# A change to a kernel

A Trainium2 kernel in raw Bass. Each change is traced through the code before it is run; then its result is given, and at the end why.

## The inputs

From the reference program:

~~~python
kernel_name = 'mk_decoder_postln_d4_seqx_r8_7cb74f'
~~~

The reference program's inputs, by name, type and shape:

~~~text
x: float32 [4, 256, 128]
ctx_768: float32 [4, 1601, 96]
mask_BxS2_bf1: bool [4, 1601]
L0_attn_WQ: float32 [128, 128]
L0_attn_WK: float32 [128, 128]
L0_attn_WV: float32 [128, 128]
L0_xattn_Wq: float32 [128, 128]
L0_xattn_Wk: float32 [96, 128]
L0_xattn_Wv: float32 [96, 128]
L0_xattn_Wo: float32 [128, 128]
L0_ffn_Ws1: float32 [128, 64]
L0_ffn_Ws2: float32 [64, 128]
L0_ffn_W1: float32 [8, 128, 64]
L0_ffn_W2: float32 [8, 64, 128]
L0_ffn_Wr: float32 [128, 8]
L1_attn_Wq: float32 [128, 128]
L1_attn_Wk: float32 [128, 128]
L1_attn_Wv: float32 [128, 128]
L1_attn_g_scale: float32 []
L1_xattn_Wq: float32 [128, 128]
L1_xattn_bq: float32 [128]
L1_xattn_Wk: float32 [96, 128]
L1_xattn_bk: float32 [128]
L1_xattn_Wv: float32 [96, 128]
L1_xattn_bv: float32 [128]
L1_ffn_router_prob: float32 [4, 256, 4]
L1_ffn_norm_w: float32 [128]
L1_ffn_norm_b: float32 [128]
L1_ffn_q_w: float32 [128, 128]
L1_ffn_q_b: float32 [128]
L1_ffn_k_w: float32 [128, 128]
L1_ffn_k_b: float32 [128]
L1_ffn_v_w: float32 [128, 128]
L1_ffn_v_b: float32 [128]
L1_ffn_o_w: float32 [128, 128]
L1_ffn_o_b: float32 [128]
L2_attn_Wq: float32 [128, 128]
L2_attn_Wk: float32 [128, 128]
L2_attn_Wv: float32 [128, 128]
L2_attn_Wo: float32 [128, 128]
L2_attn_bo: float32 [128]
L2_attn_gamma: float32 [128]
L2_attn_beta: float32 [128]
L2_xattn_Wq: float32 [128, 128]
L2_xattn_bq: float32 [128]
L2_xattn_Wk: float32 [96, 128]
L2_xattn_bk: float32 [128]
L2_xattn_Wv: float32 [96, 128]
L2_xattn_bv: float32 [128]
L2_xattn_W1: float32 [128, 256]
L2_xattn_b1: float32 [256]
L2_xattn_W2: float32 [256, 128]
L2_xattn_b2: float32 [128]
L2_ffn_gate_w: float32 [8, 128]
L2_ffn_gate_b: float32 [8]
L2_ffn_up_w: float32 [8, 408, 128]
L2_ffn_up_b: float32 [8, 408]
L2_ffn_gp_w: float32 [8, 408, 128]
L2_ffn_gp_b: float32 [8, 408]
L2_ffn_down_w: float32 [8, 128, 408]
L2_ffn_down_b: float32 [8, 128]
L3_attn_in_proj_w: float32 [4, 384, 128]
L3_attn_in_proj_b: float32 [4, 384]
L3_attn_out_proj_w: float32 [4, 128, 128]
L3_attn_out_proj_b: float32 [4, 128]
L3_attn_ffn1_w: float32 [4, 512, 128]
L3_attn_ffn1_b: float32 [4, 512]
L3_attn_ffn2_w: float32 [4, 128, 512]
L3_attn_ffn2_b: float32 [4, 128]
L3_attn_ln1_w: float32 [4, 128]
L3_attn_ln1_b: float32 [4, 128]
L3_attn_ln2_w: float32 [4, 128]
L3_attn_ln2_b: float32 [4, 128]
L3_attn_final_w: float32 [128]
L3_attn_final_b: float32 [128]
L3_xattn_Wq: float32 [128, 1024]
L3_xattn_Wk: float32 [96, 1024]
L3_xattn_Wv: float32 [96, 1024]
L3_xattn_Wo: float32 [1024, 128]
L3_xattn_bo: float32 [128]
L3_ffn_weight_q: int8 [128, 128]
L3_ffn_weight_scale: float32 [128]
L3_ffn_bias: float32 [128]
~~~

## The kernel

This version passes the check below. Parts that the changes do not touch are left out, as marked.

~~~python
from contextlib import ExitStack
import numpy as np
import concourse.bass as bass
from concourse import mybir
F32 = mybir.dt.float32
F32R = mybir.dt.float32r
BF16 = mybir.dt.bfloat16
I8 = mybir.dt.int8
U8 = mybir.dt.uint8
I32 = mybir.dt.int32
ALU = mybir.AluOpType
ACT = mybir.ActivationFunctionType
AX = mybir.AxisListType
NB, T, D = 4, 256, 128
# ... lines 15 to 21 stand in the diff
LN_EPS = 1e-5
CH = [0, 400, 800, 1199]
CHN = 402
KC, KW = [0, 400, 800, 1199], [400, 400, 399, 402]
KT0 = [128 * k for k in range(12)] + [NKEY - 128]
# ... lines 27 to 29 left out
CROSS = (1, 7)
# ... lines 31 to 37 left out
def layer_columns():
    lay = []
    def add(**kw):
        off, got = 0, {}
        for k, n in kw.items():
            got[k] = (off, n)
            off += n
# ... lines 45 to 51 stand in the diff
    add(q=512, k=512, v=128, o=128, qv=4, kv=4, lo=2, nw=1, nb=1, mt=256, mr=256, vb=128, ob=128, seln=128, seld=128)
    add(q=128, k=128, v=128, o=128, bo=128, ga=128, be=128)
    add(q=512, k=128, v=128, qv=4, lo=2, tail=1, ts=1024, kb=1, w1=256, b1=2, w2=256, b2=128, seln=128, seld=128)
    for _ in range(2):
        add(gp=NE // 2 * FE, up=NE // 2 * FE, dn=NE // 2 * 4 * 128, gb=16, ub=16, gw=8, gwb=8, idx=16)
    for L in CAUSAL:
        own = dict(ts=1024, tq=1024, kc=256, qc=256, sl=4, cma=128, cm2=128, lo=1) if L == L3A else {}
        own.update(dict(fw=128, fb=128, qt=1024, kt=8 * CD) if L == 13 else {})
        add(q=128, k=128, v=128, o=128, qb=1, kb=1, f1=512, f2=512, f1b=4, l1w=1, l1b=1, l2w=1, l2b=1, vb=128, ob=128, f2b=128,
            seln=128, seld=128, **own)
    add(bo=128, ta=16 * CD, v=1024, o=2048, tail=1)
    add(ws=128, bi=128)
# ... lines 64 to 98 left out
class Dry:
    def matmul(self, *a, **k):
        return self
    def transpose(self, *a, **k):
        return self
    def activation(self, *a, **k):
        return self
    def copy(self, *a, **k):
        return self
    def tensor_copy(self, *a, **k):
        return self
    def tensor_scalar(self, *a, **k):
        return self
    def tensor_tensor(self, *a, **k):
        return self
    def scalar_tensor_tensor(self, *a, **k):
        return self
# ... lines 116 to 125 left out
    def memset(self, *a, **k):
        return self
    def affine_select(self, *a, **k):
        return self
    def dma_start(self, *a, **k):
        return self
    def then_inc(self, *a):
        return self
# ... lines 134 to 137 left out
class Lane:
    def __init__(self, name, eng, book):
        self.name, self.eng, self.book = name, eng, book
        self.made, self.at, self.known, self.latest = 0, -1, {}, None
# ... lines 142 to 145 left out
    def sig(self, kind, *key):
        book, by = self.book, 16 if self.name == "sync" else 1
        self.made += 1
        self.latest = (kind, *key)
        if by == 16:
            kind = "_".join([kind, *map(str, dma_place(kind, *key))])
        kind = SHARED.get(kind, kind)
        if book.counting:
            owner, total = book.total.get(kind, (self.name, 0))
            assert owner == self.name and self.latest not in book.value, self.latest
            book.total[kind] = (owner, total + by)
            lane = kind if by == 16 else self.name
            book.value[self.latest] = (kind, total + by, lane, self.made, self.at)
            return None, by
        return book.sems[kind], by
    def tick(self):
        return self.sig(self.name + "_step", self.made)
    def wait_ge(self, kind, *key):
        book = self.book
        if book.counting:
            return
        name, value, lane, place, at = book.value[(kind, *key)]
        assert at <= self.at, (kind, key, book.order[self.at])
        if self.known.get(lane, 0) < place:
            self.known[lane] = place
            self.eng.wait_ge(book.sems[name], value)
class Plan:
# ... lines 173 to 175 left out
    def go(self, n, *a):
        self.order.append((n, a))
    def pop(self, n=1):
        for _ in range(n):
            for _ in range(NB):
                c = self.chains[self.turn % NB]
                self.turn += 1
                if c:
                    self.order.append(c.pop(0))
                    break
    def append(self, b, steps, rest):
        if not self.chains[b]:
            self.ripe[b], self.age[b] = self.slot + rest, self.slot
        self.chains[b] += steps
# ... lines 190 to 223 left out
def chain(L, b):
    ln = [("ln", (L, b, 0))]
    xt = [("xt", (L, b))]
    if L == 0:
        return xt + [("qk0", (b,)), ("v0", (b,)), ("s0", (b,)), ("t0", (b,)), ("av0", (b,))] + ln
    if L == 2:
        c = xt + [("r2", (b,)), ("h2", (b, 0)), ("top", (L, b)), ("sq", (b, 0)), ("h2", (b, 1)), ("eg2", (b,)), ("prob2", (b,))]
        for k in range(1, 5):
            c += [("sq", (b, k)), ("g2", (b, k))] + ([("h2", (b, k + 1))] if k < 4 else [])
        return c + [("out2", (b,))] + ln
    if L == 4:
        c = [("ctx", (L, b))] + xt + [("q4", (b,))]
        c += [("k4", (b, i)) for i in range(4)] + [("v4", (b, i)) for i in range(4)]
        for i in range(2):
            c += [("s4", (b, i))] + [("t4", (b, i, j)) for j in range(4)]
            c += [("av4", (b, i))]
        return c + ln
    if L == 6:
        return xt + [("q6", (b,)), ("k6", (b,)), ("v6", (b,)), ("t6", (b,)), ("c6", (b,)), ("a6", (b,)),
                     ("out6", (b,)), ("ln", (L, b, 0)), ("aff6", (b,)), ("ln", (L, b, 1))]
    if L == L3F:
        return [("rs", (L3X, b, 0)), ("ln", (L3X, b, 0)), ("quant", (b, 0)), ("quant", (b, 1)), ("t16", (b,)), ("out16", (b,)),
                ("rs", (L, b, 0)), ("ln", (L, b, 0)), ("store", (b,))]
def before_heads(L, b):
    xt, vv = [("xt", (L, b))], [("vv", (L, b))]
    if L == 3:
        return xt + vv + [("rows3", (b,)), ("norm3", (b,)), ("root3", (b,)), ("turn3", (b,))]
    return [("st", (L, b)), ("ln", (L, b, 0))] + xt + vv
def behind_heads(L, b):
    if L == 3:
        return [("ov", (L, b)), ("on3", (b,)), ("ln", (L, b, 0))]
    if L == 5:
        return [("ov", (L, b)), ("out5", (b,)), ("ln", (L, b, 1))]
    if L == 1:
        return [("ov", (L, b)), ("out1", (b,)), ("ln", (L, b, 0))]
    if L == 7:
        return [("ov", (L, b)), ("w17", (b,)), ("out7", (b,)), ("ln", (L, b, 0))]
    c = [("ov", (L, b)), ("out10", (L, b)), ("ln", (L, b, 1)), ("xt2", (L, b)), ("f1", (L, b, 0)), ("f1", (L, b, 1)),
         ("f2", (L, b))]
    if L == 13:
        c += [("ln", (L, b, 2)), ("aff13", (b,)), ("ln", (L, b, 3))]
    return c
def cross_ahead(L):
    steps = [("tables", (L,))] + ([("mask", (0,))] if L == 1 else []) + [("kp", (L, 0, j)) for j in range(4)]
    steps += [("sp", (L, 0, g, j)) for g in range(2) for j in range(4)]
# ... lines 269 to 281 stand in the diff
        if i < 16:
            p.go("qp", *units[i])
    def values(b):
        for j in range(4):
            if b < NB:
                p.go("vx", L, b, j)
# ... lines 288 to 343 stand in the diff
            if b + 1 < NB:
                p.go("xt", L, b + 1)
            mask(b + 1)
# ... lines 347 to 354 stand in the diff
    def project(i):
        if i < 16:
            p.go("pj", *units[i])
    def most(i):
        if i < 16:
            p.go("ms", *units[i], 0)
            p.go("ms", *units[i], 1)
    def weigh(i, k):
        if i >= 0:
            p.go("as", *units[i], k)
# ... lines 365 to 372 left out
    for i in range(17):
# ... lines 374 to 383 left out
        if i:
            _, b, g = units[i - 1]
# ... lines 386 to 391 left out
def narrow_heads(p, layers):
    units = [(L, b, g) for L in layers for b in range(NB) for g in range(4)]
    n = len(units)
    loaded, later = [L for L in layers if L <= L3A + 1], []
    def halves(i):
        L, b, _ = units[i]
# ... lines 398 to 412 left out
    def most(i, h):
        if i < n:
            p.go("mc", *units[i], h)
# ... lines 416 to 448 left out
    L = L3X
    units = [(b, q) for b in range(NB) for q in range(8)]
# ... lines 451 to 459 left out
    def most(i, j):
        if i < 32:
            p.go("mx15", *units[i], j)
# ... lines 463 to 465 left out
    def weigh(i, ks):
        for k in ks:
            p.go("av15", *units[i], k)
        if NKT - 1 in ks:
            p.go("oc15", *units[i])
# ... lines 471 to 534 left out
    for _ in range(8):
# ... lines 536 to 556 left out
    for _ in range(4):
# ... lines 558 to 595 left out
CU = [(L, b, g) for L in CROSS for b in range(NB) for g in range(4)]
SU = [(5, b, g) for b in range(NB) for g in range(4)]
NU = [(L, b, g) for L in NARROW for b in range(NB) for g in range(4)]
XU = [(b, q) for b in range(NB) for q in range(8)]
X_TO_Z = [(5, 0), (13, 2)] + [(L, n) for L in CAUSAL for n in (0, 1)]
Z_TO_Z = [(6, 0)]
BANKS = {"sc": ("C", 1), "ss": ("S", 1), "sc15": ("S4", 1), "mx": ("D", 1), "mx15": ("M", 2), "av": ("A", 1), "as": ("A", 1), "aw": ("A", 1), "mc": ("S", 1), "se": ("S", 1),
         "av15": ("A", 1), "s4": ("S", 1)}
BANKS.update({n: ("M", 1) for n in (
# ... lines 605 to 611 stand in the diff
         "k4": "k4_copied", "v4": "v4_copied", "s4": "exp4", "s4b": "exp4", "s4c": "exp4", "t4": "p4_copied", "av4": "sum_out4",
         "q6": "exp_q6", "k6": "exp_k6", "v6": "v6_copied", "t6": "t6_copied", "c6": "c6_copied", "a6": "a6_copied",
         "gate": "exp_gate", "ex": "product", "down": "acc", "f1": "hidden", "f2": "x2", "tab": "table", "qp15": "q_split",
         "mx15": "chunk_max15", "mr15": "q_max15", "v15": "values15", "out15": "acc15", "t16": "q16_copied", "sc": "p", "ss": "p_self",
# ... lines 616 to 639 left out
def decoder(nc, A, out):
    order = make_order()
    book = Signals(order)
    with ExitStack() as ctx:
        def sb(name, cols, dt=F32, rows=128):
            return ctx.enter_context(nc.sbuf_tensor(name, [rows, cols], dt))
        def ps(name, cols):
            return ctx.enter_context(nc.psum_tensor(name, [128, cols], F32))
        bank_tile = ps("banks", 7 * 512)
# ... lines 649 to 656 stand in the diff
        xT_, z_, xb_, sm_ = [[sb(f"{n}{b}", c) for b in range(NB)] for n, c in (("xT", T), ("z", T), ("xb", T), ("sm", 192))]
        ctxs = [sb(f"ctx{i}", NKEY) for i in range(2)]
        ks = [sb(f"ks{i}", NKEY, F32R) for i in range(4)]
        Vb = [sb(f"V{i}", NKT * 16 * 9) for i in range(2)]
        Vs = [sb(f"Vs{i}", 288) for i in range(NB)]
        P = sb("P", 4096)
        k_high, k_low = ks[3], sb("k_low", NKEY, F32R)
        qbd = [sb(f"qbd{i}", 1024, F32R) for i in range(3)]
# ... lines 665 to 678 stand in the diff
        On_, rden_ = [sb(f"On{i}", T) for i in range(NB)], sb("rden", T)
        tmp = [sb(f"tmp{b}", 1792) for b in range(NB)]
        tiles = {"S": ((3, 4), (5, 6)), "M": ((0,), (1,), (2,)), "S4": ((3,), (4,), (5,), (6,)), "C": ((0,), (1,), (2,)),
                 "D": ((3, 4), (5, 6)), "E": ((3,), (4,), (5,), (6,)), "A": ((7,),)}
        tile_of, users_before, turn, user = {}, {}, dict.fromkeys(tiles, 0), {}
        def assign(n, a, pool, i, key):
            of = tiles[pool][turn[pool] % len(tiles[pool])]
            turn[pool] += 1
# ... lines 687 to 693 stand in the diff
                    continue
                pool, many = banks(n, a)
                if pool == "A":
# ... lines 697 to 705 left out
        def W(L, name, rows=128):
            o, n = LAY[L][name]
            o += COLUMN_OF[L]
            return wslot[SLOT_OF[L]][0:rows, o:o + n]
# ... lines 710 to 712 left out
            return ap.rearrange("p (t d) -> p t d", t=2)
        def wide(ap):
# ... lines 715 to 721 stand in the diff
        def narrow_unit(L, b, g):
            u = NU.index((L, b, g))
            return u, ks[u % 3][:, 0:4 * T], ks[u % 3][:, 4 * T:5 * T]
# ... lines 725 to 727 left out
        def mask_in(b):
            return tmp[b] if b else O_[1]
        def v_cross(b):
            return Vb[b % 2][:, :].rearrange("p (k h e) -> p k h e", k=NKT, h=16)
        def v_self(L, b):
# ... lines 733 to 740 stand in the diff
        def p_narrow(u):
            return P[:, 2048 * (u % 2):2048 * (u % 2) + 2048].rearrange("p (r n) -> p r n", r=4)
# ... lines 743 to 758 left out
        def tensor(T_):
            pe = T_.eng
            def bank(n, *a, i=0):
                for done in users_before[(n, *a, i)]:
                    T_.wait_ge(*done)
                return tile_of[(n, *a, i)]
# ... lines 765 to 774 left out
            for n, a in T_.steps():
# ... lines 776 to 814 left out
                elif n == "av0":
                    b, = a
                    T_.wait_ge("p0_copied", b)
                    T_.wait_ge("v0_copied", b)
# ... lines 819 to 827 left out
                elif n == "sp":
                    L, b, g, j = a
                    T_.wait_ge("tables", L)
                    T_.wait_ge("keys_low", L, b, 3)
# ... lines 832 to 838 stand in the diff
                elif n == "qp":
                    L, b, g = a
                    x, m = source(L, b), bank(n, *a)
                    pe.matmul(m[:, 0:T], W(L, "q")[:, 128 * g:128 * g + 128], x, start=True, stop=True).then_inc(
                        *T_.sig("qp_mm", *a))
                elif n == "mx":
# ... lines 845 to 856 stand in the diff
                    if n == "mr":
                        mxt = Mx[CU.index(a) % 2]
                        T_.wait_ge("row_max", *a)
                    elif n == "ml":
                        mxt = Mx5[SU.index(a) % 2]
                        T_.wait_ge("head_max", *a, 1)
                    else:
# ... lines 864 to 885 stand in the diff
                        av = bank(n, *a)
# ... lines 887 to 893 stand in the diff
                    L, b, j = a
                    T_.wait_ge("w", L)
# ... lines 896 to 977 left out
                elif n == "sl":
                    L, b, g = a
                    hi, lo = split_qk(L, b)
# ... lines 981 to 983 left out
                    mk, mq = m[:, 0:256], m[:, 256:512]
# ... lines 985 to 991 left out
                elif n == "mc":
                    L, b, g, h = a
                    u, kk, qq = narrow_unit(L, b, g)
# ... lines 995 to 1231 left out
                elif n == "mx15":
# ... lines 1233 to 1235 left out
                    qq, kh = qbd[XU.index((b, q)) % 3], last_keys(b)[0]
                    for i in range(2):
                        s0 = CH[2 * (j % 2) + i]
# ... lines 1239 to 1267 left out
                elif n == "av15":
# ... lines 1269 to 1271 left out
                    if k == 0:
                        T_.wait_ge("values15", b, q, 3)
                        av = bank(n, *a)
# ... lines 1275 to 1300 left out
        def scalar(S):
            act = S.eng
            for n, a in S.steps():
                if n in ("xt", "xt2"):
# ... lines 1305 to 1308 left out
                    if L == 5 or L in CAUSAL:
                        S.wait_ge("w", L)
                        sc, bi = ("nw", "nb") if L == 5 else ("l1w", "l1b") if n == "xt" else ("l2w", "l2b")
# ... lines 1312 to 1315 left out
                elif n == "qk0":
                    S.wait_ge("qk0_mm", *a)
                    act.copy(tmp[a[0]][:, 0:512], tile_of[(n, *a, 0)]).then_inc(*S.sig("qk0_copied", *a))
                elif n == "v0":
                    S.wait_ge("v0_mm", *a)
                    act.copy(tmp[a[0]][:, 512:768], tile_of[(n, *a, 0)][:, 0:256]).then_inc(*S.sig("v0_copied", *a))
# ... lines 1322 to 1328 left out
                elif n == "t0":
                    S.wait_ge("t0_mm", *a)
                    act.copy(tmp[a[0]][:, 0:512], tile_of[(n, *a, 0)]).then_inc(*S.sig("p0_copied", *a))
                elif n == "kp":
# ... lines 1333 to 1336 left out
                    act.copy(k_high[:, KC[j]:KC[j] + KW[j]], tile_of[(n, *a, 0)][:, 0:KW[j]]).then_inc(*S.sig("keys_high", *a))
                elif n == "sp":
                    L, b, g, j = a
                    c, kk, _ = cross_unit(L, b, g)
# ... lines 1341 to 1347 stand in the diff
                    L, b, g = a
                    c = CU.index(a)
                    col, m = W(L, "qv")[:, g:g + 1], tile_of[(n, *a, 0)]
                    S.wait_ge("w", L)
                    S.wait_ge("qp_mm", *a)
                    if c:
                        S.wait_ge("q_slots", *CU[c - 1])
# ... lines 1355 to 1368 stand in the diff
                    S.wait_ge("vx_mm", *a)
                    if b >= 2:
                        S.wait_ge("av_mm", L, b - 2, 3, NKT - 1)
                    dst = v_cross(b)[:, k0:k0 + w, :, 0:8]
                    src = m[:, 0:128 * w].rearrange("p (k h e) -> p k h e", k=w, h=16)
                    if j == 3:
                        S.wait_ge("w", L)
                        act.activation(dst, src, ACT.Identity, scale=W(L, "tail")).then_inc(*S.sig("values", *a))
                    else:
                        act.activation(dst, src, ACT.Copy, scale=1.0).then_inc(*S.sig("values", *a))
                elif n == "oc":
                    L, b, g = a
                    S.wait_ge("av_mm", L, b, g, NKT - 1)
                    if b >= 2:
                        S.wait_ge("ov_mm", L, b - 2)
                    act.copy(O_[b % 2][:, 256 * g:256 * g + 256], a_tile[:, 0:256]).then_inc(*S.sig("o_part", *a))
# ... lines 1385 to 1408 left out
                elif n == "turn3":
                    S.wait_ge("turn3_mm", *a)
                    act.copy(tmp[a[0]][:, 512:1024], tile_of[(n, *a, 0)]).then_inc(*S.sig("qk3", *a))
                elif n == "vv":
# ... lines 1413 to 1417 left out
                    act.activation(v_self(L, b)[:, :, :, 0:d],
                                   tile_of[(n, *a, 0)][:, 0:256].rearrange("p (k h e) -> p k h e", k=2, h=H),
                                   ACT.Copy, scale=1.0).then_inc(*S.sig("values_self", *a))
                elif n == "turn":
                    L, j = a
                    if L == L3A and j == 1:
                        S.wait_ge("slopes")
                        act.copy(P[:, 0:1024].bitcast(F32R), P[:, 1024:2048]).then_inc(*S.sig("consts"))
                elif n == "kq":
                    L, b = a
                    hi = split_qk(L, b)[0]
                    if b >= 2:
                        S.wait_ge("sl_mm", L, b - 2, 3)
# ... lines 1431 to 1437 stand in the diff
                    else:
                        S.wait_ge("kq_mm", *a)
                        m = tile_of[(n, *a, 0)]
                        act.activation(hi[:, 0:256], m[:, 0:256], ACT.Identity, bias=W(L, "qb"))
                        act.activation(hi[:, 256:512], m[:, 256:512], ACT.Identity, bias=W(L, "kb")).then_inc(
# ... lines 1443 to 1475 left out
                elif n == "ml":
                    s, kk, qq = self_unit(*a)
# ... lines 1478 to 1504 left out
                elif n == "k4":
                    b, j = a
                    S.wait_ge("k4_mm", *a)
                    lo, hi = (1200 - CH[3], CHN) if j == 3 else (0, 400)
# ... lines 1509 to 1517 left out
                elif n == "s4":
# ... lines 1519 to 1524 left out
                    for j in range(4):
                        lo, w = (1, 401) if j == 3 else (0, 400)
# ... lines 1527 to 1651 left out
        def vector(V):
            dve = V.eng
            def own():
                V.wait_ge(*V.latest)
# ... lines 1656 to 1672 left out
            for n, a in V.steps():
# ... lines 1674 to 1697 left out
                elif n == "s0":
# ... lines 1699 to 1701 left out
                    sc = tmp[b][:, 768:1280]
# ... lines 1703 to 1705 left out
                    dve.tensor_reduce(sm_[b][:, 20:22], v2(sc), AX.X, ALU.max, negate=True).then_inc(*V.sig("max0", b))
# ... lines 1707 to 1715 left out
                elif n == "tables":
                    L, = a
                    V.wait_ge("w", L)
                    V.wait_ge("q_zeros", 1)
                    if L == 7:
                        V.wait_ge("sl_mm", 3, 3, 3)
                    last = dve.tensor_copy(qbd[2][:, :], W(L, "ts"))
                    if L == 1:
                        last = dve.tensor_copy(turn_mask, W(L, "tm"))
                    last.then_inc(*V.sig("tables", L))
                elif n == "mask":
                    b, = a
                    V.wait_ge("mask", b)
# ... lines 1729 to 1736 stand in the diff
                    V.wait_ge("keys_high", *a)
                    if b:
                        V.wait_ge("sp_mm", L, b - 1, 3, 3)
                    dve.scalar_tensor_tensor(k_low[:, KC[j]:KC[j] + KW[j]], k_high[:, KC[j]:KC[j] + KW[j]].bitcast(F32), -1.0,
                                             tile_of[(n, *a, 0)][:, 0:KW[j]], ALU.mult, ALU.add).then_inc(*V.sig("keys_low", *a))
                elif n == "qp":
# ... lines 1743 to 1752 stand in the diff
                    at = 16 * h + 4 * qt + j
                    V.wait_ge("mx_mm", *a)
                    dve.tensor_reduce(part[c % 2][:, at:at + 9:8].unsqueeze(2),
# ... lines 1756 to 1765 stand in the diff
                    V.wait_ge("m_zeros")
                    if c >= 2:
                        V.wait_ge("mr_mm", *CU[c - 2])
# ... lines 1769 to 1879 left out
                elif n == "root3":
# ... lines 1881 to 1887 left out
                    dve.tensor_tensor(rows.rearrange("p (h d) -> p h d", d=8), rows.rearrange("p (h d) -> p h d", d=8),
                                      rs.unsqueeze(2).to_broadcast([128, 64, 8]), ALU.mult).then_inc(*V.sig("rows3_normed", b))
# ... lines 1890 to 1894 left out
                elif n == "turn":
                    L, j = a
                    if L == 3 and j == 2:
# ... lines 1898 to 1904 stand in the diff
                        if L == L3A:
                            V.wait_ge("av_mm", 7, 3, 3, NKT - 1)
                            for g in range(4):
                                last = dve.tensor_scalar(P[:, 1024 + T * g:1024 + T * g + T], W(L, "qc"), W(L, "sl")[:, g:g + 1], None,
# ... lines 1909 to 1922 left out
                        dve.scalar_tensor_tensor(ks[3][:, T:5 * T], P[:, 0:1024], W(L, "lo"), P[:, 1024:2048], ALU.mult,
                                                 ALU.add).then_inc(*V.sig("turn", L))
                elif n == "kq":
                    L, b = a
                    hi, lo = split_qk(L, b)
# ... lines 1928 to 1933 left out
                        dve.scalar_tensor_tensor(lo[:, 256:512], m[:, 256:512], W(L, "kb"), hi[:, 256:512].bitcast(F32), ALU.add,
                                                 ALU.subtract).then_inc(*V.sig("kq_low", *a))
# ... lines 1936 to 1945 left out
                elif n == "sl":
                    u, kk, qq = narrow_unit(*a)
# ... lines 1948 to 1955 left out
                elif n == "ma":
                    u, kk, qq = narrow_unit(*a)
                    V.wait_ge("mt_mm", *a)
                    dve.tensor_tensor(qq, tile_of[("mt", *a, 0)][:, 0:T], qq.bitcast(F32), ALU.add).then_inc(*V.sig("q_max_narrow", *a))
                elif n == "pk":
                    L, b, g = a
                    s, kk, qq = self_unit(*a)
# ... lines 1963 to 1967 left out
                    dve.scalar_tensor_tensor(kk[:, 0:T], h[:, 0:256], W(L, "lo")[:, 1:2], t[:, 0:256], ALU.mult, ALU.add).then_inc(
                        *V.sig("k_self", *a))
                    dve.scalar_tensor_tensor(t[:, 256:512], h[:, 256:512], W(L, "lo")[:, 0:1], t[:, 256:512], ALU.mult,
                                             ALU.add).then_inc(*V.tick())
# ... lines 1972 to 2005 left out
                    dve.tensor_tensor(z, z, W(5, "mr"), ALU.mult).then_inc(*V.tick())
# ... lines 2007 to 2151 left out
                elif n == "split":
                    b, j = a
                    kh, kl = last_keys(b)
                    s0, w = KC[j], KW[j]
# ... lines 2156 to 2166 left out
                elif n == "mx15":
                    b, q, j = a
                    v = XU.index((b, q))
                    for i in range(2):
                        at = 4 * (j // 2) + 2 * (j % 2) + i
# ... lines 2172 to 2188 left out
                        dve.scalar_tensor_tensor(total15(v), p_last(v, k), W(L3X, "tail"), total15(v), ALU.mult, ALU.add).then_inc(
                            *V.sig("sums15", b, q))
# ... lines 2191 to 2203 left out
                elif n == "quant" and a[1] == 0:
                    b, _ = a
                    s, qz = sm_[b], tmp[b][:, 0:256]
                    am, sc, ri = s[:, 26:28], s[:, 28:30], s[:, 30:32]
# ... lines 2208 to 2213 left out
                elif n == "quant":
                    b, _ = a
# ... lines 2216 to 2224 left out
                elif n == "out16":
                    b, = a
                    sc, m, z = sm_[b][:, 28:30], tile_of[(n, b, 0)], z_[b][:, :]
# ... lines 2228 to 2237 left out
        def gpsimd(G):
            pool = G.eng
            def base(b, bias, *done):
                pool.tensor_tensor(v2(xb_[b][:, :]), v2(xrow(b)), wide(bias), ALU.add).then_inc(*done)
# ... lines 2242 to 2248 stand in the diff
                        last = pool.memset(q[:, :], 0.0)
                    last.then_inc(*G.sig("m_zeros"))
                elif n == "ones":
                    L, = a
# ... lines 2253 to 2255 left out
                    for i in range(2):
                        pool.memset(v_cross(i)[:, :, :, 8:9], 1.0).then_inc(*G.tick())
                        G.wait_ge(*G.latest)
                        pool.memset(v_cross(i)[0:63, NKT - 1, :, 8:9], 0.0).then_inc(*G.sig("v_ones", L, i))
# ... lines 2260 to 2327 left out
        def sync(Y):
            sp = Y.eng
            for n, a in Y.steps():
# ... lines 2331 to 2335 left out
                elif n == "load":
                    L, = a
                    for b in range(NB):
# ... lines 2339 to 2345 left out
                        elif L in BEHIND_LAYER:
                            Y.wait_ge("x", BEHIND_LAYER[L], b)
                    o, w = COLUMN_OF[L], LAY[L]["_n"]
                    sp.dma_start(wslot[SLOT_OF[L]][:, o:o + w], A[f"w{L}"]).then_inc(*Y.sig("w", L))
                elif n == "ctx":
                    L, b = a
                    if L == L3X and b >= 2:
                        Y.wait_ge("v15_mm", b - 2, 7, 3)
                        Y.wait_ge("keys15", b - 2, 3)
                    elif L == 4 and b >= 2:
                        Y.wait_ge("v4_mm", b - 2, 3)
                    elif L in CROSS and b >= 2:
                        Y.wait_ge("kp_mm", L, b - 2, 3)
                        Y.wait_ge("vx_mm", L, b - 2, 3)
                    elif L == 4:
                        Y.wait_ge("x", 1, b + 2)
                    elif L == 7:
                        Y.wait_ge("v4_mm", b + 2, 3)
                        for i in range(0 if b else NB):
                            Y.wait_ge("x", 5, i)
                    elif L == L3X:
                        Y.wait_ge("x", 7, b + 2)
                        for i in range(NB if b else 0):
                            Y.wait_ge("x", 13, i)
                    sp.dma_start(ctxs[b % 2][0:CR, :], A["ctx"][b]).then_inc(*Y.sig("ctx", L, b))
# ... lines 2371 to 2377 stand in the diff
                    sp.dma_start(out[b].rearrange("(t p) d -> p t d", p=128), v2(xrow(b))).then_inc(*Y.sig("stored", b))
            Y.wait_ge("stored", NB - 1)
# ... lines 2380 to 2382 left out
        for kind in book.total:
            book.sems[kind] = ctx.enter_context(nc.semaphore("s_" + kind))
        block = ctx.enter_context(nc.Block())
        @block.tensor
        def _(eng):
            tensor(Lane("tensor", eng, book))
        @block.scalar
        def _(eng):
            scalar(Lane("scalar", eng, book))
        @block.vector
        def _(eng):
            vector(Lane("vector", eng, book))
        @block.gpsimd
        def _(eng):
            gpsimd(Lane("gpsimd", eng, book))
        @block.sync
        def _(eng):
            sync(Lane("sync", eng, book))
def pack_inputs(I):
    f = np.float32
    I = {k: np.asarray(v) for k, v in I.items()}
    A = {}
    A["x"] = np.ascontiguousarray(I["x"])
    ctx = np.zeros((NB, CR, NKEY), f)
    ctx[:, 0:CD] = I["ctx_768"].transpose(0, 2, 1)
    ctx[:, CD + 1] = 1.0
    A["ctx"] = ctx
# ... lines 2410 to 2416 stand in the diff
    A["wq8"] = np.ascontiguousarray(I["L3_ffn_weight_q"].T).view(np.int32)
    Ws = [np.zeros((128, LAY[i]["_n"]), f) for i in range(NLAYER)]
    def put(L, name, a, rows=None):
        o, n = LAY[L][name]
        a = np.asarray(a)
        Ws[L][0:a.shape[0], o:o + a.shape[1]] = a
    def spread(w, d, which):
        R, _ = slots(d)
        G = 128 // R
        o = np.zeros((w.shape[0], 512), f)
        for h in range(128 // d):
            c = (h // G) * 128 + (h % G) * R + 1
            for s in range(3):
                o[:, c + s * d:c + s * d + d] = w[:, h * d:h * d + d]
        return o
    def blocks(d, rows, value=1.0):
        R, _ = slots(d)
# ... lines 2434 to 2440 left out
    def lows(d):
        R, _ = slots(d)
# ... lines 2443 to 2466 left out
    tail = np.ones((128, 1), f)
# ... lines 2468 to 2492 left out
    def cross(L, p, bq=None, bk=None, bv=None, mask=False):
# ... lines 2494 to 2496 left out
        row = np.zeros((1, 512), f) if bq is None else spread(bq[None, :], 8, 0)
        if mask:
            row = row + blocks(8, [31])
        put(L, "qv", vec(row))
        put(L, "lo", lows(8))
        put(L, "tail", tail)
        put(L, "ts", turns((0, 1), (2,)))
        kb = np.zeros((128, 1), f)
# ... lines 2505 to 2513 stand in the diff
    put(2, "s1", I["L0_ffn_Ws1"])
    put(2, "w1", I["L0_ffn_W1"].transpose(1, 0, 2).reshape(128, 512))
# ... lines 2516 to 2562 left out
        L, e = 8 + k, slice(4 * k, 4 * k + 4)
# ... lines 2564 to 2573 left out
    qc, sl = np.zeros((128, T), f), np.zeros((128, 4), f)
# ... lines 2575 to 2591 left out
        L = L3A + l
# ... lines 2593 to 2641 left out
~~~

## The check

Each version is built for the chip and then run in the instruction-level simulator with its race detector on. The run must end, and the outputs must be finite and agree with the reference within bounds. A version can fail by a data race, a semaphore race, a deadlock, NaN or inf, wrong values, a read of memory that it has not written, or a refusal by the build. The simulator fills memory that was never written with NaN and refuses most reads of bytes that still belong to an earlier tile. The race detector takes semaphore waits and drains, with what follows from them, as order. Queue order serves between TensorE's matmuls and transposes, except in the row-tile case below; on another engine it does not order a compute instruction's write after an earlier compute instruction's read, whatever the distance. It also counts as data races, when nothing orders them, two engines on one PSUM bank and 32-partition quadrant, reads included; two matmuls from different row tiles of one tiling mode into one bank and quadrant; and two Pool instructions in which different Q7 cores both read or both write the same 16 partitions, the cores being counted from each operand's start partition. A wait on an engine's compute instruction covers its earlier compute instructions. Most reads of SBUF or PSUM bytes last written under another tensor's name are refused, padding included.

## Change 1, to the kernel above

~~~diff
--- before.py
+++ after.py
@@ -15,7 +15,6 @@
 NKEY, CD = 1601, 96
 CR = CD + 2
 NKT = 13
-KPAIRS = 7
 MW = 401
 BIG = float(2.0 ** 100)
 C8 = 8 ** -0.5
@@ -45,7 +44,7 @@
         got["_n"] = off
         lay.append(got)
     add(q=128, k=128, v=128, band=512)
-    add(q=512, k=128, v=128, o=128, qv=4, lo=2, tail=1, ts=1024, kb=1, tm=128, seln=128, seld=128)
+    add(q=512, k=128, v=128, o=128, qv=4, lo=2, tail=1, ts=1024, kb=1, tm=512, seln=128, seld=128)
     add(s1=64, w1=512, s2=128, w2=512, r=8, idx=16)
     add(wq=128, wk=128, v=128, g=1, ts=1024, tq=1024, kc=256, seln=128, seld=128)
     add(q=128, k=128, v=128, qb=1)
@@ -269,13 +268,13 @@
     return steps + [("vx", (L, 0, j)) for j in range(4)]
 def cross_layer(p, L):
     units = [(L, b, g) for b in range(NB) for g in range(4)]
-    chunks = [(qt, j) for qt in range(2) for j in range(4)]
+    chunks = [(h, qt, j) for h in range(2) for qt in range(2) for j in range(4)]
     def keys(b, j0, n):
         for j in range(j0, j0 + n):
             if b < NB:
                 p.go("kp", L, b, j)
-    def spread(i):
-        for j in range(4):
+    def spread(i, j0, n):
+        for j in range(j0, j0 + n):
             if i < 16:
                 p.go("sp", *units[i], j)
     def queries(i):
@@ -288,56 +287,56 @@
     def mask(b):
         if L == 1 and b < NB:
             p.go("mask", b)
-    def most(i, h):
+    def most(i):
         if i < 16:
-            p.go("mx", *units[i], h, *todo[h].pop(0))
-    def weigh(i, k):
-        if k >= 0:
+            p.go("mx", *units[i], *todo.pop(0))
+    def weigh(i, *tiles):
+        for k in tiles:
             p.go("av", *units[i], k)
-        elif k < -1 and i:
-            _, b, g = units[i - 1]
-            p.go("av", L, b, g, NKT + 1 + k)
-            if k == -2:
-                p.go("oc", L, b, g)
-                if g == 3 and L == 1:
-                    p.append(b, behind_heads(1, b) + chain(2, b) + before_heads(3, b), 1)
-                elif g == 3:
-                    p.append(b, behind_heads(L, b), 1)
+    def heads_done(i):
+        _, b, g = units[i]
+        p.go("oc", L, b, g)
+        if g == 3 and L == 1:
+            p.append(b, behind_heads(1, b) + chain(2, b) + before_heads(3, b), 1)
+        elif g == 3:
+            p.append(b, behind_heads(L, b), 1)
     p.go("ctx", L, 1)
     for after in (2, 3, 4, 5) if L == 1 else (8,):
         weights(p, after)
     p.go("xt", L, 0)
     queries(0)
-    queries(1)
-    todo = [list(chunks), list(chunks)]
-    for _ in range(8):
-        most(0, 0)
-        most(0, 1)
+    todo = list(chunks)
+    for _ in range(16):
+        most(0)
     p.go("mr", *units[0])
     p.go("mq", *units[0])
+    queries(1)
     for i, (_, b, g) in enumerate(units):
-        todo = [list(chunks), list(chunks)]
-        for half in range(14):
-            k, own = half // 2, half % 2
-            weigh(i, half - 3)
-            most(i + 1, 1 - own)
-            p.go("sc", L, b, g, k, 2 * own)
-            p.go("sc", L, b, g, k, 2 * own + 1)
-            if half in (4, 9):
-                most(i + 1, own)
-            if half % 2 == 0 and L == 1:
+        todo = list(chunks)
+        for k in range(0, NKT, 2):
+            for n in range(4 if k < 12 else 2):
+                p.go("sc", L, b, g, k + n // 2, n % 2)
+                if n < 2 and k < 12 or n == 2 and k % 4 != 2:
+                    most(i + 1)
+            if k:
+                weigh(i, k - 2, k - 1)
+            if k == 8:
+                most(i + 1)
+            if L == 1:
                 p.deal(False)
         p.deal(False)
         if i == 14 and L == 1:
             p.go("turn", 3, 2)
         if g == 2:
             keys(b + 1, 2, 2)
-        spread(i + 2)
+        spread(i + 2, 0, 2)
         if i + 1 < 16:
             p.go("mr", *units[i + 1])
+            p.go("mq", *units[i + 1])
+        spread(i + 2, 2, 2)
         queries(i + 2)
-        if i + 1 < 16:
-            p.go("mq", *units[i + 1])
+        weigh(i, 12)
+        heads_done(i)
         if g == 0:
             values(b + 1)
         if g == 1:
@@ -347,8 +346,6 @@
             keys(b + 1, 0, 2)
         if g == 3 and b + 2 < NB:
             p.go("ctx", L, b + 2)
-    weigh(16, -3)
-    weigh(16, -2)
 def wide_heads(p):
     L = 5
     units = [(L, b, g) for b in range(NB) for g in range(4)]
@@ -605,7 +602,7 @@
     "xt", "xt2", "qk0", "v0", "s0", "t0", "av0", "vv", "pj", "ms", "ml", "kq", "sl", "mt", "ov", "on3", "out1",
     "w17", "out7", "r2", "h2", "g2", "out2", "rows3", "turn3", "q4", "k4", "v4", "s4b", "s4c", "t4", "av4", "q6", "k6", "v6", "t6", "c6",
     "a6", "out5", "out6", "gate", "ex", "down", "out10", "f1", "f2", "tab", "qp15", "mr15", "v15", "out15", "t16", "out16")})
-FREED = {"xt": "xT", "xt2": "xT2", "qk0": "qk0_copied", "v0": "v0_copied", "s0": "scores0", "t0": "p0_copied", "kp": "keys_low", "sp": "keys", "qp": "q_rounded", "mx": "chunk_max", "mr": "q_max", "vx": "values", "vv": "values_self", "ms": "head_max",
+FREED = {"xt": "xT", "xt2": "xT2", "qk0": "qk0_copied", "v0": "v0_copied", "s0": "scores0", "t0": "p0_copied", "kp": "keys_low", "sp": "keys", "qp": "q_rounded", "mx": "chunk_max", "mr": "q_max_s", "vx": "values", "vv": "values_self", "ms": "head_max",
          "mc": "head_max", "mt": "q_max_narrow", "kq": "kq_low", "sl": "slots", "se": "p_narrow", "ml": "q_max_self", "ov": "heads_out", "on3": "sum_out", "out1": "sum_out", "out5": "sum_out",
          "out6": "sum_out", "out7": "sum_out", "out2": "sum_out", "out16": "sum_out", "av0": "sum_out", "out10": "x1",
          "w17": "hidden7", "r2": "logits2", "h2": "relu2", "g2": "gated2", "rows3": "rows3_copied", "turn3": "qk3", "q4": "q4_copied",
@@ -649,8 +646,8 @@
         a_tile = ps("heads", 512)
         wslot = [sb("wslot0", SLOT_COLS[0]), sb("wslot1", SLOT_COLS[1])]
         X = sb("X", NB * T)
-        cst = sb("cst", 128 + 1)
-        ident, neg_half = cst[:, 0:128], cst[:, 128:129]
+        cst = sb("cst", 128 + 1 + 4)
+        ident, neg_half, of_head = cst[:, 0:128], cst[:, 128:129], cst[:, 129:133]
         ones_row, ones_col = sb("ones_row", 128, rows=1), sb("ones_col", 1)
         identr, cmr = sb("identr", 128, F32R), sb("cmr", CHN, F32R)
         wqb, wqi, identb = sb("wqb", 128, BF16), sb("wqi", 32, I32), sb("identb", 128, BF16)
@@ -665,14 +662,14 @@
         qbd5 = [ks[3][:, 512 * i:512 * i + 512] for i in range(2)]
         Mx5 = [ctxs[0][:, 256 * i:256 * i + 256] for i in range(2)]
         XO = ctxs[1][:, 0:NB * T]
-        qsl = [qbd[0][:, T * i:T * i + T] for i in range(3)]
+        qsl = cmr[:, 0:T]
         tqs, hq = [sb(f"tqs{i}", 512) for i in range(2)], sb("hq", 1024, F32R)
         hqs = [hq[:, 512 * i:512 * i + 512] for i in range(2)]
-        tqc, hqc = tqs[0][:, 0:T], qbd[1][:, 0:T]
+        tqc, hqc = tqs[0][:, 0:T], tqs[0][:, T:2 * T].bitcast(F32R)
         turn_k = [(qbd[2][:, 256 * g:256 * g + 128], qbd[2][:, 256 * g + 128:256 * g + 256]) for g in range(4)]
         turn_q = [(hq[:, 256 * g:256 * g + 128], hq[:, 256 * g + 128:256 * g + 256]) for g in range(4)]
         konst_k, konst_q = ks[3][:, 0:T], [ks[3][:, T + T * g:2 * T + T * g] for g in range(4)]
-        turn_mask, mask_rows = hq[:, 804:932], [hq[:, 0:CHN], hq[:, CHN:2 * CHN], qbd[1][:, 512:512 + CHN], cmr[:, :]]
+        mask_rows, turn_mask = hq[:, 0:CHN], hq[:, CHN:CHN + 512]
         part = [sb(f"part{i}", 32) for i in range(2)]
         Mx = [sb(f"Mx{i}", 256) for i in range(2)]
         O_ = [sb(f"O{i}", 1024) for i in range(2)]
@@ -687,7 +684,7 @@
             tile_of[(n, *a, i)] = a_tile[:, :] if pool == "A" else bank_tile[:, 512 * of[0]:512 * of[-1] + 512]
             users_before[(n, *a, i)] = [done for k in of for done in user.get(k, ())]
             for k in of:
-                user[k] = (key, ("slots_v", *a)) if n == "sl" else (key,)
+                user[k] = (key, ("slots_v", *a)) if n == "sl" else ((*key, 1), ("q_max_v", *a, 1)) if n == "mr" else (key,)
         def place_banks():
             for n, a in order:
                 if n not in BANKS:
@@ -715,7 +712,7 @@
             return ap.unsqueeze(1).to_broadcast([128, 2, 128])
         def cross_unit(L, b, g):
             c = CU.index((L, b, g))
-            return c, ks[c % 3], qsl[c % 3]
+            return c, ks[c % 3], qbd[c % 2]
         def self_unit(L, b, g):
             s = SU.index((L, b, g))
             return s, ks[s % 3], qbd5[s % 2]
@@ -733,8 +730,8 @@
             if L == 5:
                 return Vs[b][:, 0:272].rearrange("p (k h e) -> p k h e", k=2, h=8)
             return Vs[b][:, :].rearrange("p (k h e) -> p k h e", k=2, h=16)
-        def p_cross(c, k, r):
-            i = (4 * (KPAIRS * c + k) + r) % 8
+        def p_cross(c, k, h):
+            i = (2 * (NKT * c + k) + h) % 8
             return P[:, 512 * i:512 * i + 512]
         def p_self(s):
             return P[:, 1024 * (s % 4):1024 * (s % 4) + 1024]
@@ -832,7 +829,7 @@
                     m, s0 = bank(n, *a), CH[j]
                     if L == 1:
                         T_.wait_ge("mask_row", b)
-                        pe.matmul(m[:, 0:CHN], turn_mask, mask_rows[j], start=True, stop=False)
+                        pe.matmul(m[:, 0:CHN], turn_mask[:, 128 * j:128 * j + 128], mask_rows, start=True, stop=False)
                     pe.matmul(m[:, 0:CHN], turn_k[g][0], k_high[:, s0:s0 + CHN], start=(L != 1), stop=False)
                     pe.matmul(m[:, 0:CHN], turn_k[g][1], k_low[:, s0:s0 + CHN], start=False, stop=True).then_inc(
                         *T_.sig("sp_mm", *a))
@@ -845,12 +842,11 @@
                     L, b, g, h, qt, j = a
                     c, kk, qq = cross_unit(L, b, g)
                     T_.wait_ge("keys", L, b, g, 3)
-                    T_.wait_ge("q_slots", L, b, g)
+                    T_.wait_ge("q_wide", L, b, g)
                     m, s0 = bank(n, *a), CH[j]
                     for i in range(2):
-                        row = 32 * (2 * h + i)
-                        last = pe.matmul(m[:, 512 * i:512 * i + CHN], qq[row:row + 32, 128 * qt:128 * qt + 128],
-                                         kk[row:row + 32, s0:s0 + CHN], start=True, stop=True)
+                        at = T * (2 * h + i) + 128 * qt
+                        last = pe.matmul(m[:, 512 * i:512 * i + CHN], qq[:, at:at + 128], kk[:, s0:s0 + CHN], start=True, stop=True)
                     last.then_inc(*T_.sig("mx_mm", *a))
                 elif n in ("mr", "ml", "mt"):
                     L, b, g = a
@@ -864,22 +860,24 @@
                         mxt = Mx[NU.index(a) % 2]
                         T_.wait_ge("head_max", *a, 1)
                     m = bank(n, *a)
-                    pe.transpose(m[:, 0:128], mxt[:, 0:128], ident)
-                    pe.transpose(m[:, 128:256], mxt[:, 128:256], ident).then_inc(*T_.sig(n + "_mm", *a))
+                    if n == "mr":
+                        pe.matmul(m[:, 0:T], identr[:, :], qsl, start=True, stop=False)
+                        pe.matmul(m[:, 0:128], mxt[:, 0:128], ident, start=False, stop=False)
+                        pe.matmul(m[:, 128:256], mxt[:, 128:256], ident, start=False, stop=True).then_inc(*T_.sig("mr_mm", *a))
+                    else:
+                        pe.transpose(m[:, 0:128], mxt[:, 0:128], ident)
+                        pe.transpose(m[:, 128:256], mxt[:, 128:256], ident).then_inc(*T_.sig(n + "_mm", *a))
                 elif n == "sc":
-                    L, b, g, k, r = a
+                    L, b, g, k, h = a
                     c, kk, qq = cross_unit(L, b, g)
-                    T_.wait_ge("q_max", L, b, g)
-                    m = bank(n, *a)
-                    for i in range(1 if k == KPAIRS - 1 else 2):
-                        s0 = KT0[2 * k + i]
-                        last = pe.matmul(m[:, 256 * i:256 * i + 256], kk[32 * r:32 * r + 32, s0:s0 + 128], qq[32 * r:32 * r + 32, :],
-                                         start=True, stop=True)
-                    last.then_inc(*T_.sig("sc_mm", *a))
+                    T_.wait_ge("q_max_s", L, b, g, h)
+                    T_.wait_ge("q_max_v", L, b, g, h)
+                    pe.matmul(bank(n, *a), kk[:, KT0[k]:KT0[k] + 128], qq[:, 512 * h:512 * h + 512], start=True, stop=True).then_inc(
+                        *T_.sig("sc_mm", *a))
                 elif n == "av":
                     L, b, g, k = a
-                    for r in range(4):
-                        T_.wait_ge("p", L, b, g, k // 2, r)
+                    T_.wait_ge("p", L, b, g, k, 0)
+                    T_.wait_ge("p", L, b, g, k, 1)
                     if k == 0:
                         T_.wait_ge("values", L, b, 3)
                         T_.wait_ge("v_ones", L, b % 2)
@@ -887,7 +885,7 @@
                     c = CU.index((L, b, g))
                     for r in range(4):
                         last = pe.matmul(av[32 * r:32 * r + 9, 0:256], v_cross(b)[:, k, 4 * g + r, :],
-                                         p_cross(c, k // 2, r)[:, 256 * (k % 2):256 * (k % 2) + 256], start=(k == 0),
+                                         p_cross(c, k, r // 2)[:, 256 * (r % 2):256 * (r % 2) + 256], start=(k == 0),
                                          stop=(k == NKT - 1))
                     last.then_inc(*T_.sig("av_mm", *a))
                 elif n == "vx":
@@ -1341,7 +1339,7 @@
                     S.wait_ge("w", L)
                     S.wait_ge("sp_mm", *a)
                     if c >= 3:
-                        S.wait_ge("sc_mm", *CU[c - 3], KPAIRS - 1, 3)
+                        S.wait_ge("sc_mm", *CU[c - 3], NKT - 1, 1)
                     act.activation(kk[:, KC[j]:KC[j] + KW[j]], tile_of[(n, *a, 0)][:, 0:KW[j]], ACT.Identity, bias=W(L, "kb")).then_inc(
                         *S.sig("keys", *a))
                 elif n == "qp":
@@ -1355,14 +1353,20 @@
                     act.activation(hqc, m[:, 0:T], ACT.Identity, bias=col)
                     act.activation(tqc, m[:, 0:T], ACT.Identity, bias=col).then_inc(*S.sig("q_rounded", *a))
                 elif n == "sc":
-                    L, b, g, k, r = a
-                    c, w = CU.index((L, b, g)), 256 if k == KPAIRS - 1 else 512
+                    L, b, g, k, h = a
+                    c = CU.index((L, b, g))
                     S.wait_ge("sc_mm", *a)
-                    i = KPAIRS * c + k - 2
+                    i = NKT * c + k - 4
                     if i >= 0:
-                        S.wait_ge("av_mm", *CU[i // KPAIRS], min(2 * (i % KPAIRS) + 1, NKT - 1))
-                    act.activation(p_cross(c, k, r)[:, 0:w], tile_of[(n, *a, 0)][:, 0:w], ACT.Exp, scale=C8).then_inc(
-                        *S.sig("p", *a))
+                        S.wait_ge("av_mm", *CU[i // NKT], i % NKT)
+                    act.activation(p_cross(c, k, h), tile_of[(n, *a, 0)], ACT.Exp, scale=C8).then_inc(*S.sig("p", *a))
+                elif n == "mq":
+                    qq = cross_unit(*a)[2]
+                    S.wait_ge("mr_mm", *a)
+                    for h in range(2):
+                        r = 2 * h
+                        act.copy(qq[32 * r:32 * r + 32, T * r:T * r + T], tile_of[("mr", *a, 0)][32 * r:32 * r + 32, 0:T]).then_inc(
+                            *S.sig("q_max_s", *a, h))
                 elif n == "vx":
                     L, b, j = a
                     m, k0, w = tile_of[(n, *a, 0)], 4 * j, min(4, NKT - 4 * j)
@@ -1431,7 +1435,7 @@
                     elif L > L3A:
                         S.wait_ge("sl_mm", L - 1, b + 2, 3)
                     elif L == 3:
-                        S.wait_ge("sc_mm", 1, 3, 3, KPAIRS - 1, 3)
+                        S.wait_ge("sc_mm", 1, 3, 3, NKT - 1, 1)
                     if L == 3:
                         S.wait_ge("qk3", b)
                         act.copy(hi, tmp[b][:, 512:1024]).then_inc(*S.sig("kq_rounded", *a))
@@ -1729,8 +1733,8 @@
                     if b:
                         V.wait_ge("sp_mm", 1, b - 1, 3, 3)
                     for j in range(4):
-                        last = dve.tensor_scalar(mask_rows[j][0:1, :], mask_in(b)[0:1, 0:MW].bitcast(U8)[:, CH[j]:CH[j] + CHN], -1.0, BIG,
-                                                 ALU.add, ALU.mult)
+                        last = dve.tensor_scalar(mask_rows[32 * j:32 * j + 1, :], mask_in(b)[32 * j:32 * j + 1, 0:MW].bitcast(U8)[:, CH[j]:CH[j] + CHN],
+                                                 -1.0, BIG, ALU.add, ALU.mult)
                     last.then_inc(*V.sig("mask_row", b))
                 elif n == "kp":
                     L, b, j = a
@@ -1743,10 +1747,15 @@
                     L, b, g = a
                     c, kk, qq = cross_unit(*a)
                     V.wait_ge("q_rounded", *a)
-                    if c >= 3:
-                        V.wait_ge("sc_mm", *CU[c - 3], KPAIRS - 1, 3)
-                    dve.scalar_tensor_tensor(qq[:, :], hqc.bitcast(F32), W(L, "lo")[:, 0:1], tqc, ALU.mult, ALU.add).then_inc(
+                    if c:
+                        V.wait_ge("mr_mm", *CU[c - 1])
+                    dve.scalar_tensor_tensor(qsl, hqc.bitcast(F32), W(L, "lo")[:, 0:1], tqc, ALU.mult, ALU.add).then_inc(
                         *V.sig("q_slots", *a))
+                    own()
+                    if c >= 2:
+                        V.wait_ge("sc_mm", *CU[c - 2], NKT - 1, 1)
+                    dve.tensor_tensor(qq[:, :].rearrange("p (r n) -> p r n", r=4), qsl.bitcast(F32).unsqueeze(1).to_broadcast([128, 4, T]),
+                                      of_head.unsqueeze(2).to_broadcast([128, 4, T]), ALU.mult).then_inc(*V.sig("q_wide", *a))
                 elif n == "mx":
                     L, b, g, h, qt, j = a
                     c = CU.index((L, b, g))
@@ -1756,10 +1765,12 @@
                                       tile_of[(n, *a, 0)].rearrange("p (i n) -> p i n", i=2)[:, :, 0:CHN], AX.X, ALU.max).then_inc(
                         *V.sig("chunk_max", *a))
                 elif n == "mq":
-                    c, kk, qq = cross_unit(*a)
+                    qq = cross_unit(*a)[2]
                     V.wait_ge("mr_mm", *a)
-                    dve.tensor_tensor(qq[:, :], tile_of[("mr", *a, 0)][:, 0:T], qq[:, :].bitcast(F32), ALU.add).then_inc(
-                        *V.sig("q_max", *a))
+                    for h in range(2):
+                        r = 2 * h + 1
+                        dve.tensor_copy(qq[32 * r:32 * r + 32, T * r:T * r + T], tile_of[("mr", *a, 0)][32 * r:32 * r + 32, 0:T]).then_inc(
+                            *V.sig("q_max_v", *a, h))
                 elif n == "mr":
                     c = CU.index(a)
                     own()
@@ -1898,7 +1909,7 @@
                         V.wait_ge("w", 3)
                         V.wait_ge("sp_mm", 1, 3, 3, 3)
                     elif L == 3:
-                        V.wait_ge("sc_mm", 1, 3, 3, KPAIRS - 1, 3)
+                        V.wait_ge("sc_mm", 1, 3, 3, NKT - 1, 1)
                     if j == 0:
                         V.wait_ge("w", L)
                         V.wait_ge("sp_mm", 7, 3, 3, 3)
@@ -2242,7 +2253,7 @@
             for n, a in G.steps():
                 if n == "start":
                     pool.memset(ones_row[:, :], 1.0).then_inc(*G.sig("ones"))
-                    for q in (qbd[1], hq, cmr):
+                    for q in (hq, cmr):
                         last = pool.memset(q[:, :].bitcast(F32), 0.0)
                     last.then_inc(*G.sig("q_zeros", 1))
                     for q in Mx:
@@ -2371,7 +2382,8 @@
                     if L == 1:
                         if b:
                             Y.wait_ge("x", 0, b)
-                        sp.dma_start(mask_in(b)[0:1, 0:MW].bitcast(I32), A["mask"][b:b + 1, :]).then_inc(*Y.sig("mask", b))
+                        sp.dma_start(mask_in(b)[0:128:32, 0:MW].bitcast(I32), A["mask"][b:b + 1, :].to_broadcast([4, MW])).then_inc(
+                            *Y.sig("mask", b))
                 elif n == "store":
                     b, = a
                     Y.wait_ge("x", L3F, b)
@@ -2410,7 +2422,8 @@
     mask = np.zeros((NB, 4 * MW), np.uint8)
     mask[:, 0:NKEY] = np.ascontiguousarray(I["mask_BxS2_bf1"]).view(np.uint8)
     A["mask"] = mask.view(np.int32)
-    cst = np.zeros((128, 129), f)
+    cst = np.zeros((128, 133), f)
+    cst[:, 129:133] = np.repeat(np.eye(4, dtype=f), 32, axis=0)
     cst[:, 0:128] = np.eye(128, dtype=f)
     cst[:, 128] = -0.5
     A["cst"] = cst
@@ -2505,9 +2518,10 @@
         kb[0::32] = 1.0
         put(L, "kb", kb)
         if mask:
-            tm = np.zeros((1, 128), f)
-            tm[0, 31::32] = 1.0
-            put(L, "tm", tm)
+            tm = np.zeros((128, 4, 128), f)
+            for j in range(4):
+                tm[32 * j, j, 31::32] = 1.0
+            put(L, "tm", tm.reshape(128, 512))
         selectors(L, 8)
     cross(1, "L0_xattn_", mask=True)
     put(1, "o", I["L0_xattn_Wo"])
~~~

### Trace

1. The hunks, in order.
 - KPAIRS goes; column `tm` of layer 1 grows from 128 to 512.
 - `cross_layer`: 16 chunks `(h, qt, j)`, spread in two halves, `sc` in steps of key pairs, `mq` directly behind `mr`, `oc` inside its own unit.
 - FREED: `mr` is freed by `q_max_s`. `assign` adds `q_max_v`.
 - `cst` gets 4 columns, `of_head`. `qsl` becomes `cmr[:, 0:T]`, `hqc` moves to `tqs[0]`, `turn_mask` becomes `hq[:, 402:914]`, `mask_rows` becomes `hq[:, 0:402]`.
 - `cross_unit` gives `qbd[c % 2]`; `p_cross` has 8 slots of 512 over (key tile, half).
 - TensorE: `sp` mask matmul, `mx` with K=128, `mr` as three accumulating matmuls, `sc` with 512 columns, `av` waits.
 - ScalarE: `sp`, `sc`, a new `mq`, `kq`. VectorE: mask rows, `qp` with `q_wide`, `mq`, `turn`.
 - Pool: `qbd[1]` is no longer cleared. Sync: mask DMA to partitions 0, 32, 64, 96. Packing of `cst` and `tm`.

2. Does `todo` run out or keep a rest? Per unit, k = 0..10 gives two `most` each, 12. `n == 2 and k % 4 != 2` holds for k = 0, 4, 8 (k = 12 has only n = 0, 1), 3 more. `if k == 8` adds one. That is 16, the length of `chunks`; the opening loop also takes 16. At i = 15, `most(16)` does nothing. The count is exact.

3. P slots. Slot is `(2 * (NKT * c + k) + h) % 8`, so k and k-4 share a pair. ScalarE waits `av_mm` of index `NKT * c + k - 4`. First unit: k=4 needs av 0; `weigh(0, 0, 1)` stood in pair k=2, earlier in the order. Middle: unit c, k=0..3 need tiles 9..12 of unit c-1; `weigh(i, 12)` closes unit c-1 before the next begins. Unit 31, k=12 needs av 8, issued at pair k=10. Every wait looks backwards in the order, so `assert at <= self.at` holds. At c=16 layer 5 has used P in between; ScalarE's `sc_mm` wait is on a TensorE instruction later than the layer-5 `as` reads, and a wait covers earlier instructions.

4. `av` on TensorE: waits `p` of (k,0) and (k,1); rows r = 0..3 read slot `r // 2`, columns `256 * (r % 2)`. `sc` half h reads `qq[:, 512h:512h+512]`, that is heads 2h and 2h+1. The layouts match.

5. `qsl` is now single. Can `q_slots` of c overwrite it while c-1 is read? TensorE reads it in `mr` (c-1): `V.wait_ge("mr_mm", *CU[c - 1])` answers that. VectorE's own `q_wide` (c-1) read it too, and queue order does not order a write after a read there. `mx` (c-1) waits `q_wide`, `mr` follows on TensorE, so `mr_mm` (c-1) implies that read is over. Order: `queries(1)` stands after `mr` 0, `queries(i + 2)` after `mr` i+1. The read of `qsl` behind the write has `own()` on `q_slots`.

6. `qbd[c % 2]`: `q_wide` (c) rewrites all 1024 columns, so the dropped memset of `qbd[1]` leaves no unwritten byte. It waits `sc_mm` of c-2 at (12, 1), the last `sc`; at `queries(i + 2)` that is unit i, already ordered. For layer 7, `tables` waits `sl_mm` 3,3,3 before. `of_head` is `repeat(eye(4), 32)`, [128, 4], so block r keeps rows 32r..32r+31 only. Both `tensor_tensor` inputs are SBUF and start at partition 0.

7. `of_head` comes by the `cst` DMA. Does VectorE know it has landed? `q_rounded` depends on `qp_mm`, which depends on `xT`, made by transposes with `ident` of the same tile. TensorE had to wait for that DMA, so order follows.

8. `mr`: identity times `qsl` with start, then `mxt` transposed by matmul with `ident` into columns 0:128 and 128:256, start False. The Trainium skill's PSUM page has a matmul without the first flag add where the bit is set; the first matmul set all 256 columns, so the sum is `qsl` + transposed max. That equals the old VectorE add; values are already rounded to float32r, so the identity keeps them. `identr`'s writer is in left-out lines; `identr` is a constant name next to `cmr`. If written in the start step, TensorE's waits on later work of that engine cover it; this stays open.

9. `mq`: ScalarE copies quadrants 0 and 2, VectorE 1 and 3 of one bank at once. Is this a bank conflict? The page on PSUM says different quadrants of one bank run clean, and the check counts bank and quadrant. Destination rows 32r, columns T*r are disjoint. Old readers (`mx`) and the writer `q_wide` lie before `mr_mm`. `sc` half h waits `q_max_s` h (r = 2h) and `q_max_v` h (r = 2h+1): all its new rows. Other rows in that block are zero from `q_wide`.
 The bank's next user waits `(q_max_s, ..., 1)` and `(q_max_v, ..., 1)`, each last on its engine, and no step lies between `mr` and `mq`.

10. Mask. The DMA broadcasts one DRAM row to partitions 0, 32, 64, 96; the step is on the leading dimension, a repeated source is allowed. `tmp[b]` is free after `x` 0, b. VectorE reads row 32j, bytes CH[j]..CH[j]+402; the last end is 1601 within 1604. It writes `mask_rows[32j]`, other rows zero from Pool, ordered through `tables` and `q_zeros`. `tm[32j, j, 31::32]` selects row 32j for block j; other products are finite times zero (BIG = 2^100). `turn_mask` ends at 914 of 1024. Rewriting for b waits `sp_mm` 1, b-1, 3, 3. `turn` (3, 2) at i=14 follows `sp` (1,3,3), issued at i=13.

11. `hqc` in `tqs[0][:, 256:512]`: layer 5 uses this half in `pk`. Layer 7's ScalarE write waits `qp_mm`, and ScalarE has already taken layer 5's exponentials, which depend on `pk` through its query slots, in left-out lines. `cmr` in later layers: both engines wait `mr_mm` 7,3,3 in their `mq`, so a later write by either is behind TensorE's read.

12. `ks[c % 3]`: `sp` (c) waits `sc_mm` of c-3 at (12, 1); `sc` and `mx` of that unit are earlier on TensorE. Row 31 of other heads times a zero query stays zero.

13. Space and semaphores: `cst` adds 16 bytes; `tm` adds at most 1536 bytes if layer 1 fixes a slot's width, and the slot table is left out. Semaphore kinds rise by two net, total not shown.

14. Weighing: no printed line shows a fault. The riskiest new access is the shared `mr` bank read by two engines; the row ranges by quadrant and the two-key release in `assign` close it. What remains open is `identr`'s first write and the totals. The forecast is a pass.

Verdict before the run: it passes the check (chance of passing: 77 in 100).

### Result

The version passed the check. It also gave the right result on a Trainium2 chip.

## Why change 1 passed

A near version read memory that it had not written, or went out of bounds:

~~~text
RuntimeError: Attempt to read data for sbuf tensor cmr (id: 13) accessed memory that's partially uninitialized
~~~

From that version to this one:

~~~diff
--- before.py
+++ after.py
@@ -2254,5 +2254,7 @@
                 if n == "start":
                     pool.memset(ones_row[:, :], 1.0).then_inc(*G.sig("ones"))
-                    pool.memset(hq[:, :].bitcast(F32), 0.0).then_inc(*G.sig("q_zeros", 1))
+                    for q in (hq, cmr):
+                        last = pool.memset(q[:, :].bitcast(F32), 0.0)
+                    last.then_inc(*G.sig("q_zeros", 1))
                     for q in Mx:
                         last = pool.memset(q[:, :], 0.0)
~~~

The easiest place to break was the start-up clearing. The change gives `cmr` a new role: it was the fourth entry of `mask_rows`, and `qsl = cmr[:, 0:T]` now holds the queries. Apart from the start-up memset, only `qp` writes it among the printed lines, and only columns 0 to 255 of 402, on all 128 partitions. The other 146 columns get no value from that write.

In this version `for q in (hq, cmr):` with `pool.memset(q[:, :].bitcast(F32), 0.0)` still fills all of `cmr`; only `qbd[1]` left the list. The near version cleared `hq` alone, and the simulator refused a read of `cmr` as "partially uninitialized".

The printed reads of `qsl`, in `mr` and in the `q_wide` product, follow the full write of those 256 columns through `q_slots` and `own()`. So the refused read is likely in lines left out, one that takes columns past 255 or comes before `qp`; the message does not name it. That a version can fail by a read of memory that it has not written is the check's rule.

Dropping `qbd[1]` is safe: `q_wide` writes all 1024 columns before `mx` reads them. The other new risk, the `mr` bank read by ScalarE and VectorE together, does no harm because the engines take different quadrants, which the Trainium skill's PSUM page measured as clean.

The trace in hindsight. The outcome was reached without the line that the near version isolates: step 1 noted only that `qbd[1]` is no longer cleared, step 6 closed that, and no step asked why `cmr` stays in the list. Step 11 treated later use of `cmr` as a matter of writes only, not of the 146 columns that `qsl` leaves out.

Steps 9 and 6 did most of the deciding: quadrants and release keys of the `mr` bank, and the full rewrite of `qbd`. The pass settles step 8's open point on `identr` and step 13's open space and semaphore totals. Steps 7, 8, 11 and 13 leaned on left-out lines: the wait for `cst`, the writer of `identr`, the path from layer 5's `pk` to its exponentials, and the slot table.

To carry over. When a buffer changes role and its new writer fills only some columns, check that the start-up memset still covers the whole buffer for other readers, and that each buffer dropped from the memset is fully written before its first read.
